# A change to a kernel

A Trainium2 kernel in Tile for eight cores. Each change is traced through the code before it is run; then its result is given, and at the end why.

## The inputs

From the reference program:

~~~python
kernel_name = 'mk_adj_preln_d1_adj_r2_b0ef6a'
_drawn_inputs = setup_float32
def setup_float32(seed: int=0):
    np.random.seed(seed)
    _w = jnp.asarray
    def _rec_inputs():
        import jax
        import jax.numpy as jnp
        _gk = jax.random.key(0)
        x = 7.22e-05 + 1 * jax.random.normal(jax.random.fold_in(_gk, 1), (8, 1024, 512), jnp.float32)
        _a = jax.random.bernoulli(jax.random.fold_in(_gk, 2), 0.0078125, (8, 1024, 1024))
        _a = jnp.logical_or(_a, jnp.swapaxes(_a, -1, -2))
        _a = jnp.logical_or(_a, jnp.eye(1024, dtype=bool))
        _af = _a.astype(jnp.float32)
        _af = _af * jax.random.uniform(jax.random.fold_in(_gk, 3), (8, 1024, 1024), jnp.float32, 0.05, 4.42607)
        adj = _af
        return (x, adj)
    x, adj = _rec_inputs()
    def _L0_gnn_setup():
        import jax, jax.numpy as jnp
        import numpy as np
        NUM_HEADS = 16
        key = jax.random.key(0)
        ks = jax.random.split(key, 7)
        B, N, D = (16, 256, 512)
        return {'x': jax.random.normal(ks[0], (B, N, D), dtype=jnp.float32), 'spatial_encoding': jax.random.normal(ks[1], (B, N, N), dtype=jnp.float32), 'edge_encoding': jax.random.normal(ks[2], (B, N, N), dtype=jnp.float32), 'Wq': jax.random.normal(ks[3], (D, D), dtype=jnp.float32) * D ** (-0.5), 'Wk': jax.random.normal(ks[4], (D, D), dtype=jnp.float32) * D ** (-0.5), 'Wv': jax.random.normal(ks[5], (D, D), dtype=jnp.float32) * D ** (-0.5), 'Wo': jax.random.normal(ks[6], (D, D), dtype=jnp.float32) * D ** (-0.5)}
    _L0_gnn_all = _L0_gnn_setup()
    _L0_gnn_in = {k: v for k, v in _L0_gnn_all.items() if k in ('Wq', 'Wk', 'Wv', 'Wo')}
    del _L0_gnn_all
    return {'x': x, 'adj': adj, 'L0_gnn_Wq': _L0_gnn_in['Wq'], 'L0_gnn_Wk': _L0_gnn_in['Wk'], 'L0_gnn_Wv': _L0_gnn_in['Wv'], 'L0_gnn_Wo': _L0_gnn_in['Wo']}
def setup_float32(seed=0):
    import zlib
    import numpy as np
    out = dict(_drawn_inputs(seed))
    spreads = {}
    factors = {'L0_gnn_Wq': 3.005, 'L0_gnn_Wk': 2.957}
    for name, (base, spread) in spreads.items():
        noise = np.random.default_rng([zlib.crc32(name.encode()), seed]).standard_normal(out[name].shape)
        drawn = base * np.exp(spread * noise) if base else spread * noise
        out[name] = jnp.asarray(drawn.astype(out[name].dtype))
    for name, factor in factors.items():
        out[name] = (out[name] * factor).astype(out[name].dtype)
    return out
def setup_inputs():
    return {k: jnp.asarray(v).astype(jnp.bfloat16) for k, v in setup_float32(0).items()}
~~~

## The kernel

This version passes the check below. Parts that the changes do not touch are left out, as marked.

~~~python
import concourse.bass as bass
import concourse.tile as tile
from concourse import mybir
from concourse.kernels.custom_comms.operand import get_peer_info
from concourse.libnrt import PhysicalAddress, logical_to_physical_core_id
import numpy as np
BF = mybir.dt.bfloat16
F32 = mybir.dt.float32
ALU = mybir.AluOpType
ACTF = mybir.ActivationFunctionType
def input_shard_spec():
    core = ("core_a", "core_b", "hbm")
    return {"x": (core, None, None), "adj": (core, None, None)}
WIDTHS = [256, 256, 256, 128, 128]
SUPER = 3
SPLIT = 64
WARMCOLS = 4900
VC = 48
WARMSLACK = 0.2
WARMSTART = 24.0
EXB = 36
PVLAG = 2.5
FSLACK = 0.25
URGENT = 3.0
EVWAIT = 0.15
XREADY = [[2.4, 2.9], [4.7, 4.7], [6.6, 6.6], [7.8, 7.8]]
EREADY = [[3.8, 5.8], 14.2, 16.2, 17.7, 18.7]
E0KEY = [-110, -90]
LNKEY = [-100, -2, 0.1, 0.9]
RELU_ACT = {0, 1}
DEBUG = True
S_LIMIT = 32.0
E_LIMIT = 7.0e13
def kernel(tc, ins, outs):
# ... lines 35 to 39 left out
    SCALE = 512.0 ** -0.5
    groups = [list(range(8))]
    starts = [sum(WIDTHS[:i]) for i in range(len(WIDTHS))]
    NCH = len(WIDTHS)
# ... lines 44 to 52 left out
    ):
        nc.scalar.preload_act_table_set("natural_log_exp_and_others")
        x_sb = cp.tile([128, 8, 512], BF, name="x_sb")
        xr = x.rearrange("(b p) d -> p b d", p=128)
        ident = cp.tile([128, 128], BF, name="ident")
        wT = {n: cp.tile([128, 4, 512], BF, name="wT_" + n) for n in "qkvo"}
        E = [cp.tile([128, 8, w], BF, name="E%d" % i) for i, w in enumerate(WIDTHS)]
        def load_w(n, d0, d1):
            W = {"q": Wq, "k": Wk, "v": Wv, "o": Wo}[n]
            nc.sync.dma_start_transpose(out=wT[n][:, :, d0:d1], in_=W[d0:d1, :])
        def load_adj(c):
            nc.sync.dma_start_transpose(out=E[c][:], in_=adj[starts[c]:starts[c] + WIDTHS[c], :])
        adj0 = wp.tile([128, 2, 1024], BF, name="adj0", tag="every")
# ... lines 66 to 81 left out
        epst = cp.tile([128, 1], F32, name="epst")
        nc.vector.memset(epst[:], 1e-5)
        ones = cp.tile([128, 1], BF, name="ones")
        nc.gpsimd.memset(ones[:], 1.0)
        hsel = cp.tile([128, 4], BF, name="hsel")
# ... lines 87 to 89 left out
        nrm = cp.tile([128, 2, 4, 8, 4], F32, name="nrm")
        NCOL = sum(max(1, w // 128) for w in WIDTHS)
        sume = cp.tile([128, NCOL], F32, name="sume")
        nc.gpsimd.memset(sume[:], 1025.0)
        flags = cp.tile([1, NCOL + 1], F32, name="flags")
        allflags = cp.tile([1, 8, NCOL + 1], F32, name="allflags")
        bad_i = cp.tile([1, 1], mybir.dt.int32, name="bad_i")
        warm = cp.tile([128, 512], BF, name="warm")
        nc.vector.memset(warm[:], 0.0)
        hT = cp.tile([128, 4, 1024], BF, name="hT")
        qT = cp.tile([128, 4, 1024], BF, name="qT")
        kT = cp.tile([128, 4, 1024], BF, name="kT")
        v_sb = cp.tile([128, 8, 16, VC], BF, name="v_sb")
        nc.gpsimd.memset(v_sb[:], 1.0)
        wps = ring.tile([128, 512], F32, name="wps", tag="sc")
        for i in range(8):
            nc.tensor.matmul(wps[:], lhsT=warm[:, 0:128], rhs=warm[:], start=True, stop=True)
        vcopy, acopy = nc.vector.tensor_copy, nc.scalar.copy
        def transposes(ps, src, n):
            for i in range(n):
                nc.tensor.transpose(ps[:, i, :], src(i), ident[:])
        def slow_path():
            on = wp.tile([128, 512], BF, name="s_on", bufs=1)
            with tc.For_i(0, 8, 1) as nb:
                with tc.For_i(0, 4, 1) as g:
                    qs = pp.tile([128, 1, 128], BF, name="s_q", tag="ex")
                    vcopy(qs[:], qT[:, bass.ds(g, 1), bass.ds(nb * 128, 128)])
                    ks = pp.tile([128, 1, 1024], BF, name="s_k", tag="ex")
                    vcopy(ks[:], kT[:, bass.ds(g, 1), :])
                    vs = pp.tile([128, 8, 4, 32], BF, name="s_v", tag="ex")
                    vcopy(vs[:], v_sb[:, :, bass.ds(g * 4, 4), 0:32])
                    adjs = pp.tile([128, 1024], BF, name="s_adj", tag="ex")
                    nc.sync.dma_start(out=adjs[:], in_=adj[bass.ds(nb * 128, 128), :])
                    for h in range(4):
                        ps = ring.tile([128, 1024], F32, name="s_ps", tag="sc")
                        for j in range(2):
                            nc.tensor.matmul(ps[:, j * 512:(j + 1) * 512],
                                             lhsT=qs[32 * h:32 * h + 32, 0, :],
                                             rhs=ks[32 * h:32 * h + 32, 0, j * 512:(j + 1) * 512],
                                             start=True, stop=True)
                        a = wp.tile([128, 1024], F32, name="s_a", tag="every")
                        nc.vector.scalar_tensor_tensor(
                            a[:], adjs[:], 2.0, ps[:],
                            op0=ALU.mult, op1=ALU.add)
                        hi = wp.tile([128, 1], F32, name="s_hi")
                        nc.vector.tensor_reduce(hi[:], a[:], op=ALU.max, axis=mybir.AxisListType.X)
                        lo = wp.tile([128, 1], F32, name="s_lo")
                        nc.vector.tensor_reduce(lo[:], a[:], op=ALU.min, axis=mybir.AxisListType.X)
                        neg = wp.tile([128, 1], F32, name="s_neg")
                        nc.vector.tensor_scalar_mul(neg[:], hi[:], -1.0)
                        n0 = wp.tile([128, 1], F32, name="s_n0")
                        nc.vector.tensor_scalar(n0[:], hi[:], 0.0, None, op0=ALU.not_equal)
                        nz = wp.tile([128, 1], F32, name="s_nz")
                        nc.vector.scalar_tensor_tensor(nz[:], lo[:], 0.0, n0[:], op0=ALU.not_equal, op1=ALU.max)
                        p = pp.tile([128, 1024], BF, name="s_p", tag="ex")
                        rs = wp.tile([128, 1], F32, name="s_rs")
                        nc.scalar.activation(p[:], a[:], ACTF.Exp, bias=neg[:], accum_out=rs[:])
                        rc = wp.tile([128, 1], F32, name="s_rc")
                        nc.vector.reciprocal(rc[:], rs[:])
                        rn = wp.tile([128, 1], F32, name="s_rn")
                        nc.vector.tensor_tensor(rn[:], rc[:], nz[:], op=ALU.mult)
                        pt = ring.tile([128, 8, 128], BF, name="s_pt", tag="sc")
                        transposes(pt, lambda m: p[:, m * 128:(m + 1) * 128], 8)
                        pT = pp.tile([128, 8, 128], BF, name="s_pT", tag="ex")
                        vcopy(pT[:], pt[:])
                        acc = misc.tile([128, 32], F32, name="s_acc", tag="misc")
                        for m in range(8):
                            nc.tensor.matmul(acc[:], lhsT=pT[:, m, :],
                                             rhs=vs[:, m, h, :],
                                             start=m == 0, stop=m == 7)
                        nc.vector.tensor_scalar(on[:, bass.ds(g * 128 + 32 * h, 32)], acc[:], rn[:], None, op0=ALU.mult)
                ot = misc.tile([128, 4, 128], BF, name="s_ot", tag="misc")
                transposes(ot, lambda g: on[:, g * 128:(g + 1) * 128], 4)
                oTs = wp.tile([128, 4, 128], BF, name="s_oT", bufs=1)
                vcopy(oTs[:], ot[:])
                po = misc.tile([128, 512], F32, name="s_po", tag="misc")
                for g in range(4):
                    nc.tensor.matmul(po[:], lhsT=oTs[:, g, :], rhs=wT["o"][:, g, :], start=g == 0, stop=g == 3)
                nc.vector.tensor_tensor(x_sb[:, bass.ds(nb, 1), :].rearrange("p a b -> p (a b)"), po[:],
                                        x_sb[:, bass.ds(nb, 1), :].rearrange("p a b -> p (a b)"), op=ALU.add)
            for i in range(4):
                gather_store(x_sb[:, 2 * i:2 * i + 2, :], 2 * i, 2)
        def gather_store(src, b0, nbk):
            ev = wp.tile([128, 8, nbk * 512], BF, name="every", tag="every")
            with tc.collective(replica_groups=groups, shared_outs=[ev[:]], sems=1) as cc:
                inc = cc.remote_dma_broadcast_einops(ev[:], src.rearrange("p a b -> p (a b)"),
                                                     remote_sem=cc.sems[0], repeat="R p f -> S p R f")
                cc.wait_inc(cc.sems[0], inc, acquire=[ev[:]])
            for nb in range(nbk):
                n0 = (b0 + nb) * 128
                nc.sync.dma_start(out=out[:, n0:n0 + 128, :].rearrange("r p d -> p r d"),
                                  in_=ev[:].rearrange("p r (a d) -> p r a d", a=nbk)[:, :, nb, :])
        def to_rank0(cc, ev, parts, waits):
            for arm in tc.SwitchCoreId([mybir.EngineType.Pool, mybir.EngineType.SP], n=128):
                rank = arm.logical % 8
                addr = [PhysicalAddress.from_phys(logical_to_physical_core_id(arm.logical - rank + r, arm.node_id_4),
                                                  node_id=arm.node_id_4) for r in range(8)]
                if rank:
                    to = get_peer_info(arm.pa, addr[0])
                    for sem, src, ps, rows in parts:
                        cc.remote_dma(ev[ps, rank, :], src.rearrange("p a b -> p (a b)"), remote_sem=sem, pid=to.peer_pid,
                                      routing_id=to.peer_routing_id, dma_engine_mask=to.peer_dma_mask)
                    continue
                if waits and waits[0] is parts[0] or not waits:
                    cc.wait_entry_barrier(synchronizes=[ev])
                for sem, src, ps, rows in parts:
                    for nb, (r0, r1) in enumerate(rows):
                        nc.sync.dma_start(out=out[0, r0:r1, :], in_=src[:, nb, :])
                inc = sum(get_peer_info(a_, arm.pa).peer_dma_mask.bit_count() for a_ in addr[1:])
                for sem, src, ps, rows in waits:
                    cc.wait_inc(sem, inc, acquire=[ev[ps]])
                    for nb, (r0, r1) in enumerate(rows):
                        nc.sync.dma_start(out=out[1:8, r0:r1, :].rearrange("r p d -> p r d"),
                                          in_=ev[ps, 1:8].rearrange("p r (a d) -> p r a d", a=len(rows))[:, :, nb, :])
        def gather_rank0(src, r0, bw, nbk):
            every = wp.tile([128, 8, nbk * 512], BF, name="every", tag="every")
            with tc.collective(replica_groups=groups, shared_outs=[every[:]], sems=1,
                               alternate_barrier_sems=True) as cc:
                part = (cc.sems[0], src, slice(0, 128), [(r0 + nb * bw, r0 + nb * bw + bw) for nb in range(nbk)])
                to_rank0(cc, every[:], [part], [part])
        pair = []
        def gather_half(src, r0, bw, p0, first):
            if first:
                ev = wp.tile([128, 8, 512], BF, name="every", tag="every")
                ctx = tc.collective(replica_groups=groups, shared_outs=[ev[:]], sems=2, alternate_barrier_sems=True)
                pair.extend([ev, ctx, ctx.__enter__()])
            ev, ctx, cc = pair[:3]
            part = (cc.sems[0 if first else 1], src, slice(p0, p0 + bw), [(r0, r0 + bw)])
            pair.append(part)
            to_rank0(cc, ev[:], [part], [] if first else pair[3:])
            if not first:
                ctx.__exit__(None, None, None)
        SW = starts[SUPER]
        lat_table = {("PE", "ACT"): 0.2, ("PE", "DVE"): 0.2, ("ACT", "PE"): 0.17, ("ACT", "DVE"): 0.2,
                     ("DVE", "PE"): 0.16, ("DVE", "ACT"): 0.16}
        class Slot:
            def __init__(self, pool):
                self.pool, self.users, self.tile = pool, [], None
        class Op:
            def __init__(self, eng, dur, fn, deps=(), key=0.0, alloc=(), uses=(), ready=0.0, mode=0, fill=False):
                self.eng, self.dur, self.fn, self.deps, self.key = eng, dur, fn, [x for x in deps if x], key
                self.alloc, self.ready, self.mode, self.fill = list(alloc), ready, mode, fill
                self.start = self.end = None
                self.keep_warm = self.warm_cols = 0
                self.cols = 512 if fill else dur * 1900 if eng == "PE" else 0
                for sl in list(alloc) + list(uses):
                    sl.users.append(self)
                ops.append(self)
        ops = []
        POOLS = {"sc": 3, "misc": 2, "ex": EXB}
        VT = 1.83
        def mm4(ps, lhsT, rhs, kbs):
            for kb in kbs:
                nc.tensor.matmul(ps, lhsT=lhsT(kb), rhs=rhs(kb), start=kb == 0, stop=kb == 3)
        def group(key, w, lhsT, rhs, deps, evac, evac_dur, evac_deps=(), ekey=None, ready=0.0, eng="DVE"):
            sl = Slot("misc")
            parts = [[0, 1], [2, 3]] if w >= 512 else [[0, 1, 2, 3]]
            prev = None
            for i, kbs in enumerate(parts):
                def fn(kbs=kbs, me=None):
                    if kbs[0] == 0:
                        sl.tile = misc.tile([128, w], F32, name="ps", tag="misc")
                    for _ in range(me.keep_warm):
                        nc.tensor.matmul(sl.tile[:], lhsT=warm[:, 0:128], rhs=warm[:, 0:w], start=True, stop=True,
                                         skip_group_check=True)
                    mm4(sl.tile[:], lhsT, rhs, kbs)
                prev = Op("PE", len(kbs) * w / 1950.0, fn, deps=list(deps) + [prev], key=key,
                          alloc=[sl] if i == 0 else [], uses=[] if i == 0 else [sl], ready=ready)
                prev.fn = lambda f=fn, o=prev: f(me=o)
                prev.warm_cols = w if i == 0 else 0
            return Op(eng, evac_dur, lambda: evac(sl.tile), deps=[prev] + list(evac_deps), key=-1000 + key, uses=[sl])
        mv, rstd, st, hn = {}, {}, {}, {}
        hT_op = {}
        for bp in range(4):
            def f_stat(bp, b):
                if b == 0:
                    st[bp] = lp.tile([128, 2, 6], F32, name="st%d" % bp)
                    mv[bp] = lp.tile([128, 2, 2], F32, name="mv%d" % bp)
                nc.vector.bn_stats(st[bp][:, b, :], x_sb[:, 2 * bp + b, :])
            def f_aggr(bp):
                for b in range(2):
                    nc.vector.bn_aggr(mv[bp][:, b, :], st[bp][:, b, :])
            def f_rstd(bp):
                lnv = lp.tile([128, 2], F32, name="lnv")
                nc.scalar.activation(lnv[:], mv[bp][:, :, 1], ACTF.Ln, bias=epst[:])
                rstd[bp] = lp.tile([128, 2], F32, name="rstd")
                nc.scalar.activation(rstd[bp][:], lnv[:], ACTF.Exp, scale=-0.5)
            def f_hn(bp, b):
                hn[bp, b] = lp.tile([128, 512], BF, name="hn")
                nc.vector.tensor_scalar(hn[bp, b][:], x_sb[:, 2 * bp + b, :], mv[bp][:, b, 0:1],
                                        rstd[bp][:, b:b + 1], op0=ALU.subtract, op1=ALU.mult)
            parts = [[0], [1]] if bp == 0 else [[0, 1]]
            def f_tr(bp, b, sl, bs):
                if b == bs[0]:
                    sl.tile = misc.tile([128, 4, 128 * len(bs)], BF, name="ps", tag="misc")
                for kb in range(4):
                    nc.tensor.transpose(sl.tile[:, kb, (b - bs[0]) * 128:(b - bs[0] + 1) * 128],
                                        hn[bp, b][:, kb * 128:(kb + 1) * 128], ident[:])
            def f_relu_act(c0, n, sl):
                nc.scalar.activation(hT[:, :, c0:c0 + n], sl.tile[:], ACTF.Relu)
            def f_relu_dve(c0, n, sl):
                nc.vector.tensor_scalar_max(hT[:, :, c0:c0 + n], sl.tile[:], 0.0)
# ... lines 292 to 306 left out
            for bs in parts:
# ... lines 308 to 315 left out
                else:
                    hT_op[bp].append(Op("DVE", 0.6, lambda c0=c0, n=n, sl=sl: f_relu_dve(c0, n, sl), deps=[tr],
                                        key=key - 600, uses=[sl]))
        kq = {}
        def proj(n, g, c0, w, key, eng="DVE"):
            def evac(ps):
                if n == "k":
                    nc.vector.tensor_copy(kT[:, g, c0:c0 + w], ps[:])
                elif eng == "ACT":
                    nc.scalar.mul(qT[:, g, c0:c0 + w], ps[:], SCALE)
                else:
                    nc.vector.tensor_scalar_mul(qT[:, g, c0:c0 + w], ps[:], SCALE)
            bps = range(c0 // 256, (c0 + w - 1) // 256 + 1)
            o = group(key, w, lambda kb: wT[n][:, kb, g * 128:(g + 1) * 128], lambda kb: hT[:, kb, c0:c0 + w],
                      [x_ for i in bps for x_ in hT_op[i]], evac, 0.07 + w / 960.0, ready=6.0 if g == 0 else 13.0,
                      eng=eng)
            for b in range(c0 // 128, (c0 + w) // 128):
                kq[n, g, b] = o
            return o
        UPQ = sum(8 // (512 // WIDTHS[c]) for c in range(SUPER))
        proj("k", 0, 0, 256, -80)
# ... lines 337 to 349 left out
        for m in range(8):
            def evac(ps, m=m):
                vcopy(v_sb[:, m, :, 0:32], ps[:].rearrange("p (h d) -> p h d", d=32))
            v_op.append(group(3.2 + 0.55 * m, 512, lambda kb, m=m: hT[:, kb, m * 128:(m + 1) * 128],
                              lambda kb: wT["v"][:, kb, :], list(hT_op[m // 2]), evac, 0.6, ready=14.0))
        E_op = {}
        for hf in range(2):
            sl = Slot("sc")
            def f_Et(hf=hf, sl=sl):
                sl.tile = ring.tile([128, 8, 128], BF, name="adjT", tag="sc")
                transposes(sl.tile, lambda m: adj0[:, hf, m * 128:(m + 1) * 128], 8)
            def f_E0(hf=hf, sl=sl):
                nc.scalar.activation(E[0][:, :, hf * 128:(hf + 1) * 128], sl.tile[:], ACTF.Exp, scale=2.0)
            o = Op("PE", 0.5, f_Et, key=E0KEY[hf], alloc=[sl], ready=EREADY[0][hf])
            E_op[0, hf] = Op("ACT", 0.94, f_E0, deps=[o], key=E0KEY[hf], uses=[sl])
        for c in range(1, NCH):
            k0 = {0: -0.5}.get(c, (sum(8 // (512 // WIDTHS[i]) for i in range(c)) - 2.5) if c < SUPER else UPQ * 4 - 8 + c)
            nh = 2 if WIDTHS[c] == 256 else 1
            for hf in range(nh):
                def f_E(c=c, hf=hf, nh=nh):
                    v = E[c][:, 8 // nh * hf:8 // nh * (hf + 1)]
                    nc.scalar.activation(v, v, ACTF.Exp, scale=2.0)
                E_op[c, hf] = Op("ACT", 0.94, f_E, key=k0 + 0.8 * hf, ready=EREADY[c])
        E_part = lambda c, m: E_op[c, m // 4] if WIDTHS[c] == 256 else E_op[c, 0]
        units = [(c, g, 0, WIDTHS[c]) for g in range(4) for c in range(SUPER)]
        units += [(c, g, 0, WIDTHS[c]) for c in range(SUPER, NCH) for g in range(4)]
        units[-2:] = [(NCH - 1, 3, 0, SPLIT), (NCH - 1, 2, 0, WIDTHS[-1]), (NCH - 1, 3, SPLIT, SPLIT)]
        oT, oT_op, mine, outps = {}, {}, {}, {}
        fills = []
        step = 0
        NSTEPS = sum(w // 64 for _, _, _, w in units)
        last_mine = {}
        tail_ops = []
        for u, (c, g, o_, w) in enumerate(units):
            n0 = starts[c] + o_
            mpb = 512 // w
            nsteps = 8 // mpb
            nbk = max(1, w // 128)
            bw = min(128, w)
            last = u == len(units) - 1
            split = w != WIDTHS[c]
            ex_sl, mult = {}, {}
            for mp in range(nsteps):
                sls = [Slot("sc"), Slot("sc")]
                def f_fill(c=c, g=g, n0=n0, w=w, mpb=mpb, mp=mp, sls=sls, me=None):
                    for sl in sls:
                        sl.tile = ring.tile([128, 2, mpb, w], F32, name="sc", tag="sc")
                    for _ in range(me.keep_warm):
                        nc.tensor.matmul(sls[0].tile[:, 0], lhsT=warm[:, 0:128],
                                         rhs=warm[:].rearrange("p (a b) -> p a b", a=mpb), start=True, stop=True,
                                         skip_group_check=True)
                    for mi in range(mpb):
                        m = mpb * mp + mi
                        for h in range(4):
                            nc.tensor.matmul(sls[h // 2].tile[:, h % 2, mi, :],
                                             lhsT=kT[32 * h:32 * h + 32, g, m * 128:(m + 1) * 128],
                                             rhs=qT[32 * h:32 * h + 32, g, n0:n0 + w],
                                             start=True, stop=True, skip_group_check=True)
                deps = {kq["k", g, m] for m in range(mpb * mp, mpb * mp + mpb)}
                deps |= {kq["q", g, b] for b in range(n0 // 128, (n0 + w - 1) // 128 + 1)}
                fo = Op("PE", 0.3, f_fill, deps=list(deps) + fills[-1:], key=step, alloc=sls, mode=1, fill=True)
                fills.append(fo)
                fo.fn = lambda f=f_fill, o=fo: f(me=o)
                for hp in range(2):
                    es = Slot("ex")
                    def f_exp(es=es, sl=sls[hp], mpb=mpb, w=w):
                        es.tile = pp.tile([128, 2, mpb, w], BF, name="ex", tag="ex")
                        nc.scalar.activation(es.tile[:], sl.tile[:], ACTF.Exp)
                    eo = Op("ACT", 0.905, f_exp, deps=[fo], key=step + 0.4 * hp, alloc=[es], uses=[sls[hp]])
                    fo.exps = getattr(fo, "exps", []) + [eo]
                    def f_mult(hs, es=es, c=c, mp=mp, mpb=mpb, w=w, o_=o_):
                        nc.vector.tensor_tensor(
                            es.tile[:, hs], es.tile[:, hs],
                            E[c][:, mpb * mp:mpb * (mp + 1), o_:o_ + w].unsqueeze(1).broadcast_to(
                                [128, hs.stop - hs.start, mpb, w]), op=ALU.mult)
                    halves = [slice(0, 1), slice(1, 2)] if last else [slice(0, 2)]
                    mo = [Op("DVE", 0.07 + 0.53 / len(halves), lambda f=f_mult, hs=hs: f(hs),
                             deps=[eo] + ([E_op[0, 0], E_op[0, 1]] if c == 0 else
                                          [E_part(c, mpb * mp), E_part(c, mpb * mp + mpb - 1)]),
                             key=step + 0.4 * hp, uses=[es]) for hs in halves]
                    mult[mp, hp] = mo
                    ex_sl[mp, hp] = es
                step += 1
            acc = Slot("sc") if last else Slot("misc")
            if last:
                order = [([mp], hp, [h]) for mp in range(nsteps) for hp in range(2) for h in range(2)]
            else:
                order = [(range(nsteps), hp, [0, 1]) for hp in range(2)]
            prev = None
            pk = step + PVLAG if u < len(units) - 3 else step - 6 if last else step
            for i, (mps, hp, hs) in enumerate(order):
                def f_pv(i=i, hp=hp, hs=hs, mps=mps, g=g, nbk=nbk, bw=bw, mpb=mpb, acc=acc, ex_sl=ex_sl, last=last):
                    if i == 0:
                        acc.tile = (ring.tile([bw, 4, nbk, VC], F32, name="acc", tag="sc") if last else
                                    misc.tile([bw, 4, nbk, VC], F32, name="acc", tag="misc"))
                    first = i == 0
                    for h in hs:
                        for nb in range(nbk):
                            for mp in mps:
                                for mi in range(mpb):
                                    m = mp * mpb + mi
                                    nc.tensor.matmul(acc.tile[:, 2 * hp + h, nb, :],
                                                     lhsT=ex_sl[mp, hp].tile[:, h, mi, nb * bw:(nb + 1) * bw],
                                                     rhs=v_sb[:, m, 4 * g + 2 * hp + h, :],
                                                     start=first, stop=m == 7, skip_group_check=True)
                                    first = False
                uses = [ex_sl[mp, hp] for mp in mps]
                prev = Op("PE", (0.039 if split else 0.0255) * len(hs) * nbk * mpb * len(mps), f_pv,
                          deps=[mult[mp, hp][h if last else 0] for mp in mps for h in hs] + [prev] + v_op,
                          key=pk + 0.01 * i, alloc=[acc] if i == 0 else [], uses=uses + ([] if i == 0 else [acc]))
            on = {}
            def f_norm(nbk=nbk, bw=bw, acc=acc, on=on):
                rc = wp.tile([bw, 4, nbk, 1], F32, name="rc")
                nc.vector.reciprocal(rc[:], acc.tile[:, :, :, 32:33])
                on[0] = wp.tile([bw, nbk, 4, 32], BF, name="on", bufs=3)
                nc.vector.tensor_tensor(on[0][:].rearrange("p nb h d -> p h nb d"), acc.tile[:, :, :, 0:32],
                                        rc[:].broadcast_to([bw, 4, nbk, 32]), op=ALU.mult)
            no = Op("DVE", 0.31 + 0.135 * nbk, f_norm, deps=[prev], key=step if last else -1000 + pk, uses=[acc])
            osl = Slot("misc")
            def f_oT(nbk=nbk, bw=bw, on=on, osl=osl):
                osl.tile = misc.tile([128, nbk, bw], BF, name="ps", tag="misc")
                for nb in range(nbk):
                    nc.tensor.transpose(osl.tile[:, nb, :], on[0][:, nb].rearrange("p h d -> p (h d)"), ident[0:bw, 0:bw])
            to = Op("PE", 0.07 * nbk, f_oT, deps=[no], key=pk + 0.5, alloc=[osl])
            on_act = u == len(units) - 2
            def f_oTe(c=c, g=g, o_=o_, nbk=nbk, bw=bw, osl=osl, on_act=on_act):
                if c not in oT:
                    oT[c] = op_.tile([128, 4, max(1, WIDTHS[c] // 128), 128], BF, name="oT", tag="oT")
                (acopy if on_act else vcopy)(oT[c][:, g, :, o_:o_ + bw], osl.tile[:])
            oT_op[c, g, o_] = (Op("ACT", 0.2, f_oTe, deps=[to], key=NSTEPS, uses=[osl]) if on_act else
                           Op("DVE", 0.07 + 0.07 * nbk, f_oTe, deps=[to], key=-1000 + pk, uses=[osl]))
            if last:
                fin = Slot("sc")
                def f_x(c=c, fin=fin):
                    fin.big = ring.tile([128, 512], F32, name="fin", tag="sc")
                    nc.tensor.matmul(fin.big[:], lhsT=ident[:], rhs=x_sb[:, starts[c] // 128, :], start=True,
                                     stop=False, skip_group_check=True)
                def f_g(gg, r0, r1, c=c, fin=fin):
                    nc.tensor.matmul(fin.big[r0:r1], lhsT=oT[c][:, gg, 0, r0:r1], rhs=wT["o"][:, gg, :], start=False,
                                     stop=False, skip_group_check=True)
                po = Op("PE", 0.37, f_x, deps=[fills[-1]], key=NSTEPS + 5, alloc=[fin])
                for gg, r0, r1 in [(0, 0, 128), (1, 0, 128), (2, 0, 128), (3, 0, SPLIT), (3, SPLIT, 128)]:
                    po = Op("PE", 0.3, lambda gg=gg, r0=r0, r1=r1: f_g(gg, r0, r1),
                            deps=[po, oT_op[c, gg, r0 if gg == 3 else 0]], key=NSTEPS + 5, uses=[fin])
                    if gg < 3:
                        continue
                    def f_cpa(r0=r0, r1=r1, fin=fin):
                        mine[r0] = wp.tile([128, 1, 512], BF, name="mine", tag="mine")
                        acopy(mine[r0][r0:r1, 0, :], fin.big[r0:r1])
                    po = Op("ACT", 0.5, f_cpa, deps=[po], key=NSTEPS + 1, uses=[fin])
                    Op("X", 0.0, lambda r0=r0, r1=r1, c=c: gather_half(mine[r0][r0:r1], starts[c] + r0, r1 - r0, r0, r0 == 0),
                       deps=[po], key=step)
            elif g == 3 and not split:
                for nb in range(nbk):
                    xs = Slot("misc")
                    prev = None
                    for gs_ in ([0, 1], [2, 3]):
                        def f_out(gs_=gs_, xs=xs, c=c, nb=nb):
                            if gs_[0] == 0:
                                xs.tile = misc.tile([128, 512], F32, name="ops", tag="misc")
                            for g in gs_:
                                nc.tensor.matmul(xs.tile[:], lhsT=oT[c][:, g, nb, :], rhs=wT["o"][:, g, :],
                                                 start=g == 0, stop=g == 3)
                        prev = Op("PE", 0.27 * len(gs_), f_out, deps=[oT_op[c, g, 0] for g in range(4)] + [prev],
                                  key=pk + 0.8, alloc=[xs] if prev is None else [], uses=[] if prev is None else [xs])
                    def f_add(xs=xs, n0=n0, nb=nb, nbk=nbk):
                        if nb == 0:
                            mine[n0] = wp.tile([128, nbk, 512], BF, name="mine", tag="mine")
                        nc.vector.tensor_tensor(mine[n0][:, nb, :], xs.tile[:], x_sb[:, n0 // 128 + nb, :], op=ALU.add)
                    ao = Op("DVE", 0.6, f_add, deps=[prev] + ([ao] if nb else []), key=-1000 + pk, uses=[xs])
                Op("X", 0.0, lambda n0=n0, nbk=nbk: gather_rank0(mine[n0][:], n0, 128, nbk), deps=[ao], key=step)
        NSTEP = step
        norm_ops = []
        def norms(which, g, b0, nb, key):
            n = "qk"[which]
            gg = range(4) if g is None else [g]
            sq = {}
            src = (qT if which == 0 else kT)[:, slice(None) if g is None else slice(g, g + 1), b0 * 128:(b0 + nb) * 128]
            def f_sq():
                sq[0] = lp.tile([128, len(gg), nb * 128], BF, name="sq", bufs=2)
                nc.gpsimd.tensor_tensor(sq[0][:], src, src, op=ALU.mult)
            so = Op("POOL", 2.1, f_sq, deps=list({kq[n, i, b] for i in gg for b in range(b0, b0 + nb)}) + norm_ops[-2:-1],
                    key=key)
            sl = Slot("misc")
            def f_mm():
                sl.tile = misc.tile([128, len(gg), nb, 4], F32, name="ps", tag="misc")
                for i in range(len(gg)):
                    for b in range(nb):
                        nc.tensor.matmul(sl.tile[:, i, b, :], lhsT=sq[0][:, i, b * 128:(b + 1) * 128], rhs=hsel[:],
                                         start=True, stop=True)
            mo = Op("PE", 0.026 * nb * len(gg), f_mm, deps=[so], key=key + 2.5, alloc=[sl])
            def f_cp():
                nc.vector.tensor_copy(nrm[:, which, gg[0]:gg[-1] + 1, b0:b0 + nb, :], sl.tile[:])
            norm_ops.append(Op("DVE", 0.11, f_cp, deps=[mo], key=-1000 + key + 2.5, uses=[sl]))
        for g in range(4):
            norms(0, g, 0, 8, UPQ * max(g, 1) + 3 + 2 * (g == 0))
            norms(1, g, 0, 8, UPQ * max(g, 1) + 7 + 2 * (g == 0))
        col = 0
        for c in range(NCH):
            sl = Slot("misc")
            nbk, bw = max(1, WIDTHS[c] // 128), min(128, WIDTHS[c])
            def f_se(c=c, sl=sl, nbk=nbk, bw=bw):
                sl.tile = misc.tile([bw, nbk], F32, name="ps", tag="misc")
                for nb in range(nbk):
                    for m in range(8):
                        nc.tensor.matmul(sl.tile[:, nb:nb + 1], lhsT=E[c][:, m, nb * bw:(nb + 1) * bw], rhs=ones[:],
                                         start=m == 0, stop=m == 7)
            def f_sc(sl=sl, nbk=nbk, bw=bw, col=col):
                nc.vector.tensor_copy(sume[0:bw, col:col + nbk], sl.tile[:])
            col += nbk
            key = 24 + 5 * c if c < SUPER else UPQ * 3 + 3 + c
            o = Op("PE", 0.23 * nbk, f_se, deps=[E_op[k_] for k_ in E_op if k_[0] == c], key=key, alloc=[sl],
                   ready=24.0)
            norm_ops.append(Op("DVE", 0.07, f_sc, deps=[o], key=-1000 + key, uses=[sl]))
        gt = {}
        def f_g1():
            mx = gt["mx"] = wp.tile([128, 2, 4, 4], BF, name="mx", bufs=1)
            nc.vector.tensor_reduce(mx[:], nrm[:].rearrange("p w g b h -> p w g h b"), op=ALU.max,
                                    axis=mybir.AxisListType.X)
            o1 = wp.tile([128, NCOL], F32, name="o1", bufs=1)
            nc.vector.tensor_scalar(o1[:], sume[:], 1.0, None, op0=ALU.is_ge)
            o2 = wp.tile([128, NCOL], F32, name="o2", bufs=1)
            nc.vector.scalar_tensor_tensor(o2[:], sume[:], E_LIMIT, o1[:], op0=ALU.is_le, op1=ALU.mult)
            okr = gt["okr"] = wp.tile([128, NCOL], BF, name="okr", bufs=1)
            nc.vector.scalar_tensor_tensor(okr[:], sume[:], 1024.0, o2[:], op0=ALU.not_equal, op1=ALU.mult)
# ... lines 575 to 577 left out
        def f_g2():
            s1.tile = misc.tile([16, 2, 128], BF, name="ps", tag="misc")
            for i in range(2):
                nc.tensor.transpose(s1.tile[:, i, :], gt["mx"][:, i].rearrange("p g h -> p (g h)"), ident[:])
        o = Op("PE", 0.13, f_g2, deps=[o], key=gk, alloc=[s1])
        def f_g3():
            hm = wp.tile([16, 2], F32, name="hm", bufs=1)
            nc.vector.tensor_reduce(hm[:], s1.tile[:], op=ALU.max, axis=mybir.AxisListType.X)
            pr = wp.tile([16, 1], F32, name="pr", bufs=1)
            nc.vector.tensor_tensor(pr[:], hm[:, 0:1], hm[:, 1:2], op=ALU.mult)
            okh = gt["okh"] = wp.tile([16, 1], BF, name="okh", bufs=1)
            nc.vector.tensor_scalar(okh[:], pr[:], S_LIMIT * S_LIMIT, None, op0=ALU.is_le)
        o = Op("DVE", 0.6, f_g3, deps=[o], key=gk, uses=[s1])
        s2 = Slot("misc")
        def f_g4():
            s2.tile = misc.tile([1, NCOL + 1], F32, name="ps", tag="misc")
            nc.tensor.matmul(s2.tile[:, 0:NCOL], lhsT=ones[:], rhs=gt["okr"][:], start=True, stop=True)
            nc.tensor.matmul(s2.tile[:, NCOL:NCOL + 1], lhsT=ones[0:16, :], rhs=gt["okh"][:], start=True, stop=True)
        o = Op("PE", 0.1, f_g4, deps=[o], key=gk, alloc=[s2])
        o = Op("DVE", 0.1, lambda: nc.vector.tensor_copy(flags[:], s2.tile[:]), deps=[o], key=gk, uses=[s2])
        def f_g5():
            with tc.collective(replica_groups=groups, shared_outs=[allflags[:]], sems=1) as cc:
                inc = cc.remote_dma_broadcast_einops(allflags[:], flags[:], remote_sem=cc.sems[0],
                                                     repeat="R p f -> S p R f")
                cc.wait_inc(cc.sems[0], inc, acquire=[allflags[:]])
        o = Op("X", 14.0, f_g5, deps=[o], key=gk)
        def f_g6():
            cnt = wp.tile([1, 1], F32, name="cnt", bufs=1)
            nc.vector.tensor_reduce(cnt[:], allflags[:].rearrange("p a b -> p (a b)"), op=ALU.add,
                                    axis=mybir.AxisListType.X)
            nc.vector.tensor_scalar(bad_i[:], cnt[:], 8.0 * (128 * NCOL + 16), None, op0=ALU.not_equal)
        Op("DVE", 0.3, f_g6, deps=[o], key=NSTEP - 2)
        INF = 1e9
# ... lines 611 to 630 left out
        def est(o):
            t = max(o.ready, 0.0)
            for x_ in o.deps:
                if x_.end is None:
                    return INF
                t = max(t, x_.end + lat_table.get((x_.eng, o.eng), 0.0 if x_.eng == o.eng else 0.2))
            cnt_ = {}
            for sl in o.alloc:
                t = max(t, slot_free(sl.pool, cnt_.get(sl.pool, 0), o.eng))
                cnt_[sl.pool] = cnt_.get(sl.pool, 0) + 1
            return t
# ... lines 642 to 733 left out
~~~

## The check

Each version is built for the chip and then run in the instruction-level simulator with its race detector on. The run must end, and the outputs must be finite and agree with the reference within bounds. A version can fail by a data race, a semaphore race, a deadlock, NaN or inf, wrong values, a read of memory that it has not written, or a refusal by the build. The simulator fills memory that was never written with NaN and refuses most reads of bytes that still belong to an earlier tile. Tile gives a tile its slot at its first write; tiles of one tag take their slots in the order in which the code first writes them, while other ready work may be reordered; a deadlock over slots is found when the kernel is built. The race detector takes semaphore waits and drains, with what follows from them, as order. Queue order serves between TensorE's matmuls and transposes, except in the row-tile case below; on another engine it does not order a compute instruction's write after an earlier compute instruction's read, whatever the distance. It also counts as data races, when nothing orders them, two engines on one PSUM bank and 32-partition quadrant, reads included; two matmuls from different row tiles of one tiling mode into one bank and quadrant; and two Pool instructions in which different Q7 cores both read or both write the same 16 partitions, the cores being counted from each operand's start partition. A wait on an engine's compute instruction covers its earlier compute instructions. Most reads of SBUF or PSUM bytes last written under another tensor's name are refused, padding included.

## Change 1, to the kernel above

~~~diff
--- before.py
+++ after.py
@@ -179,7 +179,7 @@
                 n0 = (b0 + nb) * 128
                 nc.sync.dma_start(out=out[:, n0:n0 + 128, :].rearrange("r p d -> p r d"),
                                   in_=ev[:].rearrange("p r (a d) -> p r a d", a=nbk)[:, :, nb, :])
-        def to_rank0(cc, ev, parts, waits):
+        def to_rank0(cc, ev, parts, waits, barrier=True):
             for arm in tc.SwitchCoreId([mybir.EngineType.Pool, mybir.EngineType.SP], n=128):
                 rank = arm.logical % 8
                 addr = [PhysicalAddress.from_phys(logical_to_physical_core_id(arm.logical - rank + r, arm.node_id_4),
@@ -190,7 +190,7 @@
                         cc.remote_dma(ev[ps, rank, :], src.rearrange("p a b -> p (a b)"), remote_sem=sem, pid=to.peer_pid,
                                       routing_id=to.peer_routing_id, dma_engine_mask=to.peer_dma_mask)
                     continue
-                if waits and waits[0] is parts[0] or not waits:
+                if barrier:
                     cc.wait_entry_barrier(synchronizes=[ev])
                 for sem, src, ps, rows in parts:
                     for nb, (r0, r1) in enumerate(rows):
@@ -210,13 +210,13 @@
         pair = []
         def gather_half(src, r0, bw, p0, first):
             if first:
-                ev = wp.tile([128, 8, 512], BF, name="every", tag="every")
-                ctx = tc.collective(replica_groups=groups, shared_outs=[ev[:]], sems=2, alternate_barrier_sems=True)
-                pair.extend([ev, ctx, ctx.__enter__()])
-            ev, ctx, cc = pair[:3]
+                evs = [wp.tile([128, 8, 512], BF, name="ev%d" % i, tag="ev%d" % i, bufs=1) for i in range(2)]
+                ctx = tc.collective(replica_groups=groups, shared_outs=[e[:] for e in evs], sems=2,
+                                    alternate_barrier_sems=True)
+                pair.extend([evs, ctx, ctx.__enter__()])
+            evs, ctx, cc = pair
             part = (cc.sems[0 if first else 1], src, slice(p0, p0 + bw), [(r0, r0 + bw)])
-            pair.append(part)
-            to_rank0(cc, ev[:], [part], [] if first else pair[3:])
+            to_rank0(cc, evs[0 if first else 1][:], [part], [part], first)
             if not first:
                 ctx.__exit__(None, None, None)
         SW = starts[SUPER]
@@ -371,9 +371,10 @@
                     nc.scalar.activation(v, v, ACTF.Exp, scale=2.0)
                 E_op[c, hf] = Op("ACT", 0.94, f_E, key=k0 + 0.8 * hf, ready=EREADY[c])
         E_part = lambda c, m: E_op[c, m // 4] if WIDTHS[c] == 256 else E_op[c, 0]
+        whole = set()
         units = [(c, g, 0, WIDTHS[c]) for g in range(4) for c in range(SUPER)]
         units += [(c, g, 0, WIDTHS[c]) for c in range(SUPER, NCH) for g in range(4)]
-        units[-2:] = [(NCH - 1, 3, 0, SPLIT), (NCH - 1, 2, 0, WIDTHS[-1]), (NCH - 1, 3, SPLIT, SPLIT)]
+        units[-2:] = [(NCH - 1, g, o, SPLIT) for o in range(0, WIDTHS[-1], SPLIT) for g in (2, 3)]
         oT, oT_op, mine, outps = {}, {}, {}, {}
         fills = []
         step = 0
@@ -472,52 +473,61 @@
                     nc.tensor.transpose(osl.tile[:, nb, :], on[0][:, nb].rearrange("p h d -> p (h d)"), ident[0:bw, 0:bw])
             to = Op("PE", 0.07 * nbk, f_oT, deps=[no], key=pk + 0.5, alloc=[osl])
             on_act = u == len(units) - 2
-            def f_oTe(c=c, g=g, o_=o_, nbk=nbk, bw=bw, osl=osl, on_act=on_act):
-                if c not in oT:
-                    oT[c] = op_.tile([128, 4, max(1, WIDTHS[c] // 128), 128], BF, name="oT", tag="oT")
-                (acopy if on_act else vcopy)(oT[c][:, g, :, o_:o_ + bw], osl.tile[:])
+            def f_oTe(c=c, g=g, o_=o_, nbk=nbk, bw=bw, osl=osl, on_act=on_act, split=split):
+                k_ = (c, o_, split)
+                if k_ not in oT:
+                    oT[k_] = op_.tile([128, 4, nbk, bw], BF, name="oT", tag="oT")
+                (acopy if on_act else vcopy)(oT[k_][:, g, :, :], osl.tile[:])
+            def oT_of(g, nb, c=c, o_=o_, bw=bw, split=split):
+                if split and (c, g) in whole:
+                    return oT[c, 0, False][:, g, 0, o_:o_ + bw]
+                return oT[c, o_, split][:, g, nb, :]
+            if not split:
+                whole.add((c, g))
             oT_op[c, g, o_] = (Op("ACT", 0.2, f_oTe, deps=[to], key=NSTEPS, uses=[osl]) if on_act else
                            Op("DVE", 0.07 + 0.07 * nbk, f_oTe, deps=[to], key=-1000 + pk, uses=[osl]))
+            oT_dep = lambda gg, c=c, o_=o_: oT_op[c, gg, 0 if (c, gg) in whole else o_]
             if last:
                 fin = Slot("sc")
-                def f_x(c=c, fin=fin):
+                def f_x(c=c, fin=fin, o_=o_, bw=bw):
                     fin.big = ring.tile([128, 512], F32, name="fin", tag="sc")
-                    nc.tensor.matmul(fin.big[:], lhsT=ident[:], rhs=x_sb[:, starts[c] // 128, :], start=True,
-                                     stop=False, skip_group_check=True)
-                def f_g(gg, r0, r1, c=c, fin=fin):
-                    nc.tensor.matmul(fin.big[r0:r1], lhsT=oT[c][:, gg, 0, r0:r1], rhs=wT["o"][:, gg, :], start=False,
-                                     stop=False, skip_group_check=True)
+                    nc.tensor.matmul(fin.big[o_:o_ + bw], lhsT=ident[:, o_:o_ + bw], rhs=x_sb[:, starts[c] // 128, :],
+                                     start=True, stop=False, skip_group_check=True)
+                def f_g(gg, fin=fin, o_=o_, bw=bw, oT_of=oT_of):
+                    nc.tensor.matmul(fin.big[o_:o_ + bw], lhsT=oT_of(gg, 0), rhs=wT["o"][:, gg, :], start=False,
+                                     stop=gg == 3, skip_group_check=True)
                 po = Op("PE", 0.37, f_x, deps=[fills[-1]], key=NSTEPS + 5, alloc=[fin])
-                for gg, r0, r1 in [(0, 0, 128), (1, 0, 128), (2, 0, 128), (3, 0, SPLIT), (3, SPLIT, 128)]:
-                    po = Op("PE", 0.3, lambda gg=gg, r0=r0, r1=r1: f_g(gg, r0, r1),
-                            deps=[po, oT_op[c, gg, r0 if gg == 3 else 0]], key=NSTEPS + 5, uses=[fin])
-                    if gg < 3:
-                        continue
-                    def f_cpa(r0=r0, r1=r1, fin=fin):
-                        mine[r0] = wp.tile([128, 1, 512], BF, name="mine", tag="mine")
-                        acopy(mine[r0][r0:r1, 0, :], fin.big[r0:r1])
-                    po = Op("ACT", 0.5, f_cpa, deps=[po], key=NSTEPS + 1, uses=[fin])
-                    Op("X", 0.0, lambda r0=r0, r1=r1, c=c: gather_half(mine[r0][r0:r1], starts[c] + r0, r1 - r0, r0, r0 == 0),
-                       deps=[po], key=step)
-            elif g == 3 and not split:
+                for gg in range(4):
+                    po = Op("PE", 0.3, lambda gg=gg: f_g(gg), deps=[po, oT_dep(gg)], key=NSTEPS + 5, uses=[fin])
+                def f_cpa(n0=n0, o_=o_, bw=bw, fin=fin):
+                    mine[n0] = wp.tile([128, 1, 512], BF, name="mine", tag="mine")
+                    acopy(mine[n0][o_:o_ + bw, 0, :], fin.big[o_:o_ + bw])
+                po = Op("ACT", 0.5, f_cpa, deps=[po], key=NSTEPS + 1, uses=[fin])
+                Op("X", 0.0, lambda n0=n0, o_=o_, bw=bw: gather_half(mine[n0][o_:o_ + bw], n0, bw, o_, False), deps=[po],
+                   key=step)
+            elif g == 3:
                 for nb in range(nbk):
                     xs = Slot("misc")
                     prev = None
                     for gs_ in ([0, 1], [2, 3]):
-                        def f_out(gs_=gs_, xs=xs, c=c, nb=nb):
+                        def f_out(gs_=gs_, xs=xs, nb=nb, bw=bw, oT_of=oT_of):
                             if gs_[0] == 0:
-                                xs.tile = misc.tile([128, 512], F32, name="ops", tag="misc")
+                                xs.tile = misc.tile([bw, 512], F32, name="ops", tag="misc")
                             for g in gs_:
-                                nc.tensor.matmul(xs.tile[:], lhsT=oT[c][:, g, nb, :], rhs=wT["o"][:, g, :],
+                                nc.tensor.matmul(xs.tile[:], lhsT=oT_of(g, nb), rhs=wT["o"][:, g, :],
                                                  start=g == 0, stop=g == 3)
-                        prev = Op("PE", 0.27 * len(gs_), f_out, deps=[oT_op[c, g, 0] for g in range(4)] + [prev],
+                        prev = Op("PE", 0.27 * len(gs_), f_out, deps=[oT_dep(g) for g in range(4)] + [prev],
                                   key=pk + 0.8, alloc=[xs] if prev is None else [], uses=[] if prev is None else [xs])
-                    def f_add(xs=xs, n0=n0, nb=nb, nbk=nbk):
+                    def f_add(xs=xs, n0=n0, nb=nb, nbk=nbk, bw=bw):
                         if nb == 0:
-                            mine[n0] = wp.tile([128, nbk, 512], BF, name="mine", tag="mine")
-                        nc.vector.tensor_tensor(mine[n0][:, nb, :], xs.tile[:], x_sb[:, n0 // 128 + nb, :], op=ALU.add)
+                            mine[n0] = wp.tile([bw, nbk, 512], BF, name="mine", tag="mine")
+                        nc.vector.tensor_tensor(mine[n0][:, nb, :], xs.tile[:],
+                                                x_sb[0:bw, n0 // 128 + nb, :], op=ALU.add)
                     ao = Op("DVE", 0.6, f_add, deps=[prev] + ([ao] if nb else []), key=-1000 + pk, uses=[xs])
-                Op("X", 0.0, lambda n0=n0, nbk=nbk: gather_rank0(mine[n0][:], n0, 128, nbk), deps=[ao], key=step)
+                if split:
+                    Op("X", 0.0, lambda n0=n0, o_=o_, bw=bw: gather_half(mine[n0][:], n0, bw, o_, True), deps=[ao], key=step)
+                else:
+                    Op("X", 0.0, lambda n0=n0, nbk=nbk: gather_rank0(mine[n0][:], n0, 128, nbk), deps=[ao], key=step)
         NSTEP = step
         norm_ops = []
         def norms(which, g, b0, nb, key):
~~~

### Trace

1. Hunks in order. `to_rank0` gains `barrier=True`, which replaces the test on `waits`. `gather_half` drops its `every` tile for two tiles, tags `ev0` and `ev1`, bufs=1, and waits for its own part in each call. `units` now ends in (4,2,0,64), (4,3,0,64), (4,2,64,64), (4,3,64,64). `oT` is keyed (c, o_, split), with helpers `oT_of`, `oT_dep` and set `whole`. The last unit's `fin` covers rows 64:128 only. The g==3 branch also serves the first half, with bw=64 tiles. `gather_half(..., True)` moves there.

2. Units and steps. c=0..2 give 12 units of 4 steps, 48. c=3 has w=128, 4 units of 2 steps, 56. c=4 g=0,1 gives 60, and the four halves take one step each, 64. `NSTEPS = sum(w // 64 ...)` is 48+8+4+4 = 64. The counts agree. The last unit is u=len-1 with o_=64; the ACT evacuation goes to (4,2,64).

3. Is the right `oT` read? For c=0, `f_oTe` makes oT[(0,0,False)] as [128,4,2,128] and writes [:, g, :, :], [128,2,128], matching `osl.tile`. For c=4, g=0,1 write oT[(4,0,False)]; `whole` holds (4,0) and (4,1). First half, g=0: `oT[c, 0, False][:, g, 0, 0:64]`; g=2,3: oT[(4,0,True)][:, g, 0, :]. Last half: columns 64:128 of the whole tile, then oT[(4,64,True)]. `oT_dep` gives oT_op[4,0,0], oT_op[4,1,0], oT_op[4,2,64], oT_op[4,3,64]. Every read has its writer as a dependency, and closures bind c, o_, bw, split by default arguments.

4. First half output. `xs.tile` [64,512] is one bank; lhsT is [128,64], and all four g accumulate with start at g=0. `x_sb[0:bw, 896//128 + 0]` is rows 0:64 of block 7, and both operands start at partition 0. `mine[896]` is [64,1,512]; the part is slice(0,64), rows 896:960. Shapes agree.

5. Last half. `f_x` uses lhsT `ident[:, 64:128]` and output `fin.big[64:128]`, so row 64+i receives x row 64+i. `first_mm` clears the bank on quadrants 2 and 3, exactly the quadrants that `f_g` accumulates on. `acopy` reads 64:128 and writes `mine[960][64:128]`. Rows sent are 960:1024. Rows 0:64 of `fin` are never read. No NaN enters here.

6. Scores and PV of the halves: w=64, mpb=8, so `sc` is [128,2,8,64] F32, two banks, with h%2 selecting the bank; two row tiles never share one. In `f_pv`, mi runs 0..7, `start` is true once, and the remaining columns find clear bits on quadrants 0 and 1 and overwrite. `acc` of the non-last halves is [64,4,1,48], 768 bytes, in `misc`. This closes.

7. Can the `oT` slots lock up? Seven tiles now use the tag. (4,0,False) stays live to the end and (4,0,True) until its `f_out`. With two slots, (4,64,True) needs the release of (4,0,True), which needs `f_out` and its `misc` tile. The bufs of `op_` lie in the omitted lines, so this stays possible and unproved.

8. Collective. First call: `barrier` is `first`=True, then rank 0 waits on sems[0] for inc and acquires ev0[0:64]; the second waits on sems[1] and acquires ev1[64:128]. Each semaphore has one group of senders and one wait, so neither wait can be met by the other half. Is ev1 covered by the barrier? `synchronizes=[ev]` names ev0 only, while `shared_outs` lists both. Nothing local writes ev1 before, and its tag is its own, so no earlier reader exists. How the builder treats an unsynchronised shared output is not shown. `pair` holds exactly three items, matching `evs, ctx, cc = pair`. The first call likely comes earlier, since the first half's units precede those of the last half.

9. Space. Growth is 2 × 8×512×2 = 16,384 bytes per partition. Does the old `every` shrink in return? No: `gather_rank0` with nbk=2 still asks 8×1024×2 = 16,384 per buffer. So the total matters.

10. Printed `cp` tiles in bytes: x_sb 8,192; ident 256; wT 4×4,096 = 16,384; E 8×1024×2 = 16,384; hT, qT, kT 24,576; v_sb 8×16×48×2 = 12,288; warm 1,024; nrm 1,024. That is 80,128, plus about 500 for the small ones: 80,600. `ex`: 36 × 2,048 = 73,728, giving 154,300.

11. `wp`: the default bufs is in an omitted line, but `bufs=1` on s_on, mx, o1 and `bufs=3` on `on` would be pointless for a default of 1 or 3, so 2 is the natural reading. `every` 32,768; `mine` 2×2,048 = 4,096; s_on and s_oT 2,048; `on` 3×512 = 1,536. Running total about 194,800. `sq` 2×2,048 = 4,096 gives 198,900. `hn` at least 1,024 and `oT` at least 2,048 give about 202,000 as a floor; more buffers there push it towards 208,000.

12. The Trainium skill's SBUF page gives 224 KiB active per partition less 16 KiB of DMA-descriptor scratch, so about 208 KiB. Before the change the floor fits, with at most about 11,000 bytes left. After it, 202,000 + 16,384 = 218,400, over by more than 5,000 bytes even with single buffers for `hn` and `oT`. A single-buffered `every`, which the overrides speak against, or a smaller scratch would save it.

13. Weighing. The data flow, keys, PSUM quadrants and semaphores trace clean. Left are the `oT` slots, the unsynchronised ev1, and the space for `ev0` and `ev1`. The space fault would be met first, when pools are laid out, on every schedule. The forecast is a refusal by the build for lack of SBUF; it rests on the inferred double buffering of `wp`.

Verdict before the run: the build refuses it (chance of passing: 30 in 100).

### Result

The version was refused by the build.

~~~text
ValueError: Not enough space for pool "pbuf" with 72 kb per partition, max_allocated=0 in MemoryType.SB. There was 58.4375 kb per partition left
Pool allocated at kernel.py:59
~~~

## Trying a fix

Steps 9 and 12 found it: `pbuf`'s 72 kb are likely the 36 `ex` buffers, and without the 16 kb of `ev0` and `ev1` the 58.4375 kb left would be 74.4375. One `every` slot of 16,384 bytes can hold both halves.

~~~diff
--- before.py
+++ after.py
@@ -180,5 +180,5 @@
                 nc.sync.dma_start(out=out[:, n0:n0 + 128, :].rearrange("r p d -> p r d"),
                                   in_=ev[:].rearrange("p r (a d) -> p r a d", a=nbk)[:, :, nb, :])
-        def to_rank0(cc, ev, parts, waits, barrier=True):
+        def to_rank0(cc, ev, parts, waits, barrier=None):
             for arm in tc.SwitchCoreId([mybir.EngineType.Pool, mybir.EngineType.SP], n=128):
                 rank = arm.logical % 8
@@ -191,6 +191,6 @@
                                       routing_id=to.peer_routing_id, dma_engine_mask=to.peer_dma_mask)
                     continue
-                if barrier:
-                    cc.wait_entry_barrier(synchronizes=[ev])
+                if barrier is not None:
+                    cc.wait_entry_barrier(synchronizes=[barrier])
                 for sem, src, ps, rows in parts:
                     for nb, (r0, r1) in enumerate(rows):
@@ -207,15 +207,15 @@
                                alternate_barrier_sems=True) as cc:
                 part = (cc.sems[0], src, slice(0, 128), [(r0 + nb * bw, r0 + nb * bw + bw) for nb in range(nbk)])
-                to_rank0(cc, every[:], [part], [part])
+                to_rank0(cc, every[:], [part], [part], every[:])
         pair = []
         def gather_half(src, r0, bw, p0, first):
             if first:
-                evs = [wp.tile([128, 8, 512], BF, name="ev%d" % i, tag="ev%d" % i, bufs=1) for i in range(2)]
-                ctx = tc.collective(replica_groups=groups, shared_outs=[e[:] for e in evs], sems=2,
+                evs = wp.tile([128, 2, 8, 512], BF, name="every", tag="every")
+                ctx = tc.collective(replica_groups=groups, shared_outs=[evs[:]], sems=2,
                                     alternate_barrier_sems=True)
                 pair.extend([evs, ctx, ctx.__enter__()])
             evs, ctx, cc = pair
             part = (cc.sems[0 if first else 1], src, slice(p0, p0 + bw), [(r0, r0 + bw)])
-            to_rank0(cc, evs[0 if first else 1][:], [part], [part], first)
+            to_rank0(cc, evs[:, 0 if first else 1], [part], [part], evs[:] if first else None)
             if not first:
                 ctx.__exit__(None, None, None)
~~~

The new tile takes 2 × 8 × 512 × 2 = 16,384 bytes, the size `every` already has, so 2.4375 kb should remain beside `pbuf`. The barrier covers both halves. Units of c=0..2 interleave over g, so `oT` must already have three buffers, enough for the last three tiles. Risks are the shared output's subviews, another collective opened between the two calls, and a fault in the new half-unit schedule. These weigh less than the closed space total. Chance of passing: 66 in 100.

The patched version passed the check.

The run confirms that one `every` tile holds both halves and that the build then finds room; the patched version was not run on a chip. The patch cures the fault. It gives up the separate tiles: the pair now waits for a shared slot, as before the change. `synchronizes=[barrier]`, naming both halves, was not tested alone. Both `ex` as `pbuf` and the spare 2.4375 kb rest on left-out pool lines. A lower `EXB` might also make room, if it sets the buffers of `pbuf`; that was not tried.

## Why change 1 failed

The deciding rule belongs to the tile allocator: tiles of one tag share slots sized to the largest of them, and a new tag adds slots of its own. Before the change the half gather took a slot of `every`, which `gather_rank0` with nbk=2 already sizes for 1,024 columns per rank, so it cost no space.

On a chip. The build refuses this version, so no program exists and nothing reaches a chip.

The trace in hindsight. The forecast was right, and by the real cause. Steps 9 to 12 decided it: the growth, `every` not shrinking, and the floor set against the limit. Steps 11 and 12 rested on a guess, since the default bufs of `wp` and the bufs of `hn` and `oT` are left out; the message confirms the shortage but prints none of these counts. The patched version keeps the `oT` keys of step 7, and its pass settles that doubt for this check. It does not settle step 8's doubt about an unsynchronised ev1, because the patch makes the barrier name the whole shared tile.

To carry over. When a change moves a tile from a shared tag to tags of its own, add their full slots to the SBUF total, and subtract nothing unless the old tag's largest remaining tile is smaller than the tile that moved.
